# A change to a kernel

A Trainium2 kernel in raw Bass. Each change is traced through the code before it is run; then its result is given, and at the end why.

## The inputs

From the reference program:

~~~python
kernel_name = 'mk_cond_seq_d2_seqx_r2_1e7950'
~~~

The reference program's inputs, by name, type and shape:

~~~text
x: float32 [32, 128, 512]
cond_2048: float32 [32, 1024]
mask_BxS_ff1: float32 [32, 128]
mask_BxSx1_fk1: float32 [32, 128, 1]
L0_cond_norm_w: float32 [512]
L0_cond_norm_b: float32 [512]
L0_cond_q_w: float32 [512, 512]
L0_cond_q_b: float32 [512]
L0_cond_k_w: float32 [512, 512]
L0_cond_k_b: float32 [512]
L0_cond_v_w: float32 [512, 512]
L0_cond_v_b: float32 [512]
L0_cond_emb_w: float32 [1024, 1024]
L0_cond_emb_b: float32 [1024]
L0_cond_sb_norm_w: float32 [512]
L0_cond_sb_norm_b: float32 [512]
L0_cond_out_w: float32 [512, 512]
L0_cond_out_b: float32 [512]
L1_cond_ln_w: float32 [512]
L1_cond_ln_b: float32 [512]
L1_cond_Wq: float32 [512, 512]
L1_cond_bq: float32 [512]
L1_cond_Wk: float32 [512, 512]
L1_cond_bk: float32 [512]
L1_cond_Wv: float32 [512, 512]
L1_cond_bv: float32 [512]
L1_cond_W_emb: float32 [1024, 1024]
L1_cond_b_emb: float32 [1024]
L1_cond_ln2_w: float32 [512]
L1_cond_ln2_b: float32 [512]
L1_cond_W_out: float32 [512, 512]
L1_cond_b_out: float32 [512]
~~~

## The kernel

This version passes the check below. Parts that the changes do not touch are left out, as marked.

~~~python
from contextlib import ExitStack
import concourse.bass as bass
from concourse import mybir
F32 = mybir.dt.float32
F32R = mybir.dt.float32r
BF16 = mybir.dt.bfloat16
ALU = mybir.AluOpType
ACT = mybir.ActivationFunctionType
AX = mybir.AxisListType
P = 128
GROUP = 2
EPS = 1e-5
MASKED = -1000000.0
PART_ROWS = (0, 32, 64)
class At:
    def __init__(self, reg, const):
        self.reg, self.const = reg, const
    def __add__(self, n):
        return At(self.reg, self.const + n)
    def value(self):
        return self.const if self.reg is None else self.reg + self.const
# ... lines 22 to 24 left out
        self.sem, self.earlier = sem, earlier
def done(stage, at):
    if at.reg is None and at.const < 0:
        return stage.always
    return stage.sem, (at + (1 + stage.earlier)).value()
def landed(stage, group, slot=0):
# ... lines 31 to 33 left out
def upto(stage, value):
    return stage.sem, stage.earlier + value
def build(nc, t, out):
    B, T, D = t["x"].shape
    TE = t["cond_2048"].shape[1]
    C = D // P
# ... lines 40 to 42 left out
    layers = [
        dict(H=16, nw=t["L0_cond_norm_w"], nb=t["L0_cond_norm_b"],
             W=[t["L0_cond_q_w"], t["L0_cond_k_w"], t["L0_cond_v_w"], t["L0_cond_out_w"]],
# ... lines 46 to 48 left out
        dict(H=8, nw=t["L1_cond_ln_w"], nb=t["L1_cond_ln_b"],
             W=[t["L1_cond_Wq"], t["L1_cond_Wk"], t["L1_cond_Wv"], t["L1_cond_W_out"]],
# ... lines 51 to 54 left out
    H0, H1 = layers[0]["H"], layers[1]["H"]
    DH0, DH1 = D // H0, D // H1
    HC0 = P // DH0
    WQ, WK, WV, WO = range(4)
    mask_bias = nc.dram_tensor("mask_bias", [B, P], F32, kind="Internal").ap()
    middle = nc.dram_tensor("between_layers", [B, T, D], F32, kind="Internal").ap()
    with ExitStack() as ctx:
        def sb(name, shape, dt=F32):
            return ctx.enter_context(nc.sbuf_tensor(name, shape, dt))
        def sem(name):
# ... lines 65 to 72 stand in the diff
        film_a = sb("film_a", [P, C, B])
        film_b = sb("film_b", [P, C, B])
# ... lines 75 to 83 left out
        ident = sb("ident", [P, P])
# ... lines 85 to 87 left out
        xn = sb("xn", [P, 2, D])
        stat = sb("stat", [P, 2, 2, 16])
        xt_hi = sb("xt_hi", [P, 2, C, N], F32R)
        xt_lo = sb("xt_lo", [P, 2, C, N], F32R)
        q_t = sb("q_t", [P, 2, C * N])
# ... lines 93 to 102 stand in the diff
        norm_b_wide = y_t[:].rearrange("p (c n) -> p c n", c=C)
        y_s = sb("y_s", [P, D])
        yn = sb("yn", [P, 2, D])
        z_a = sb("z_a", [P, D])
        z_s = sb("z_s", [P, 2, D])
        th = sb("th", [P, D])
        s_s = th
        s_hi = sb("s_hi", [P, 2, D], F32R)
        s_lo = sb("s_lo", [P, 2, D], F32R)
# ... lines 112 to 126 stand in the diff
        kv_blocks = [per_seq[:, 2 * GROUP + b, :] for b in range(GROUP)]
        k_max = sb("k_max", [P, 2, 2 * GROUP])
# ... lines 129 to 137 left out
        cond_in = sem("cond_in")
# ... lines 139 to 142 left out
        def stages(names, earlier=0):
            return {n: Stage(sem(n), earlier) for n in names.split()}
# ... lines 145 to 151 stand in the diff
        SETUP[f"w_in{WO}"] = 32
        STAGES = ("stats aggr rstd_a rstd_b neg_mean xn_full xn_turned xt_high xt_low "
# ... lines 154 to 168 stand in the diff
            S[l] |= {n: [Stage(v, B * l) for v in places] for n, places in moved.items()}
        src = [t["x"], middle]
# ... lines 171 to 197 left out
            step(None, None, None, at(G) + (-1), 1)
        def sequence(dram, at):
# ... lines 200 to 205 stand in the diff
            else:
                v = tile[:, :, bass.ds(at.value(), 1)]
# ... lines 208 to 210 left out
        def _(sp):
            for l, L in enumerate(layers):
                s, bk = S[l], BANKS[l]
                if l == 1:
                    sp.wait_ge(finished[0], 4)
                def load_weight(l, j):
                    sp.dma_start(raw[j], layers[l]["W"][j].rearrange("(c p) n -> p c n", p=P)
                                 ).then_inc(S[l][f"w_in{j}"].sem, 16)
# ... lines 219 to 227 left out
                def load_output():
                    rows = layers[l]["W"][WO].rearrange("(i c p) n -> i p c n", i=2, p=P)
                    for i in range(2):
                        sp.dma_start(raw_out[i], rows[i]).then_inc(s[f"w_in{WO}"].sem, 16)
# ... lines 232 to 235 left out
                def load_emb(k):
                    sp.dma_start(emb_ring[:, k % 4], L["ew"][k * P:(k + 1) * P, :]
                                 ).then_inc(s[f"emb_in{k % 4}"].sem, 16)
                def weights():
                    if l == 0:
# ... lines 241 to 247 stand in the diff
                        sp.dma_start(x_out[h * B:(h + 1) * B, 0, :],
                                     L["eb"][h * D:(h + 1) * D].rearrange("(o n) -> o n", o=1).broadcast_to([B, D])
# ... lines 250 to 253 left out
                    if l == 0:
                        sp.wait_ge(*upto(s["mask_dve"], 2))
                        sp.dma_start(mask_bias, mask_tmp[:, 1, :]).then_inc(s["mask_saved"].sem, 16)
                def ahead():
                    sp.wait_ge(*upto(S[1]["mask_dve"], 6))
                    for j, row in enumerate(PART_ROWS):
                        sp.dma_start(mask_wide[row:row + 1, :].rearrange("o (b n) -> o b n", b=B),
                                     mask_parts[:, j, :]).then_inc(S[1]["mask_moved"].sem, 16)
                def film():
                    for k in range(4, KE):
                        sp.wait_ge(*upto(s["emb_pe"], k - 3))
                        load_emb(k)
                    sp.wait_ge(*upto(s["emb_dve"], 2))
                def projected():
                    sp.wait_ge(*done(s["xn_full"], At(None, B - 1)))
                    sp.wait_ge(*done(s["stats"], At(None, B - 1)))
                    sp.wait_ge(*landed(s["stored"], At(None, 0), 0))
                    sp.wait_ge(*landed(s["stored"], At(None, 0), 1))
                    for b in range(GROUP):
                        sp.dma_start(x_in[:, b, :], middle[b]).then_inc(S[1]["x_in_full"][b].sem, 16)
                    sp.wait_ge(*upto(s["mask_col_ready"], 1))
                    sp.dma_start(mask_rows[:], layers[1]["mask"]).then_inc(S[1]["mask_in"].sem, 16)
# ... lines 276 to 285 stand in the diff
                        sp.wait_ge(*done(s["stats"], f + (b - 2)))
                        sp.dma_start(x_in[:, b, :], sequence(src[l], f + b)).then_inc(s["x_in_full"][b].sem, 16)
                def load_mask(f):
                    sp.wait_ge(*upto(s["mask_saved"], 16))
                    for b in range(GROUP):
                        sp.wait_ge(*done(s["masked3"], f + (b - 2)))
# ... lines 292 to 297 left out
                def load_back(k):
                    for b in range(GROUP):
                        sp.wait_ge(*landed(s["stored"], k + (-GROUP), b))
                        sp.dma_start(x_res[:, b, :], sequence(src[l], k + b)).then_inc(s["res_in"][b].sem, 16)
                def store(at, b):
                    sp.wait_ge(*done(s["o_out"], at))
                    sp.dma_start(sequence(dst[l], at), x_out[:, b, :]).then_inc(s["stored"][b].sem, 16)
# ... lines 305 to 326 left out
        def _(pool):
            pool.memset(ident[:], 0.0).then_inc(once, 1)
# ... lines 329 to 339 left out
            pool.tensor_tensor(pick[:], ident[:, 0:2 * B], ident[:, 2 * B:4 * B], ALU.add).then_inc(once, 1)
            pool.wait_ge(once, 7)
            pool.memset(k_max[:], 0.0).then_inc(consts, 1)
            for l, L in enumerate(layers):
                s, bk = S[l], BANKS[l]
# ... lines 345 to 366 stand in the diff
                def rsqrt_norm(b, which, mv, a_in, rs, nm, full, src_ap, dst_ap, at, dst_free):
                    v = stat[:, which, b, :]
# ... lines 369 to 371 left out
                    pool.tensor_scalar(v[:, 10:11], v[:, 6:7], -1.0, None, ALU.mult).then_inc(s[nm].sem, 1)
# ... lines 373 to 400 left out
                def add_shift(k, b):
                    pool.wait_ge(*done(s["z_a_full"], k + b))
                    pool.wait_ge(*done(s["s_full"], k + (b - 2)))
                    pool.tensor_tensor(chunks(z_s[:, b, :]), chunks(z_a[:]), film_of(film_b, k + b), ALU.add
                                       ).then_inc(s["z_full"].sem, 1)
# ... lines 406 to 409 left out
                def step(n, f, k, late, slot):
                    if k:
                        residual(k, 0)
                    if l == 0:
                        if n:
                            norm1(n, 0)
# ... lines 416 to 425 stand in the diff
                        if k:
                            add_shift(k, 1)
# ... lines 428 to 446 left out
                if l == 0:
                    pool.wait_ge(*done(s["z_full"], At(None, B - 1)))
                    pool.drain().then_inc(finished[0], 1)
        @block.scalar
        def _(act):
            act.wait_ge(consts, 1)
            for l, L in enumerate(layers):
# ... lines 454 to 456 left out
                def high_parts(l):
                    act.wait_ge(*upto(S[l]["norm_in"], 16 * 2))
                    for j in range(3):
                        act.wait_ge(*upto(S[l][f"w_in{j}"], 16))
                        for c in range(C):
                            last = act.activation(w_hi[:, j, c], raw[j][:, c], ACT.Identity, scale=col[:, NW, c:c + 1])
                        last.then_inc(S[l]["w_high"].sem, 1)
                def weights():
                    if l == 0:
# ... lines 466 to 472 stand in the diff
                    for n in ("ready_dve", "ready_pool", "ready_pe"):
                        act.wait_ge(*upto(s[n], 1))
                    act.wait_ge(*upto(s[f"w_in{WO}"], 32))
                    for i in range(2):
                        last = act.activation(w_hi[:, WO, 2 * i:2 * i + 2], raw_out[i], ACT.Copy, scale=0.5)
                    last.then_inc(s["w_high"].sem, 1)
# ... lines 479 to 485 stand in the diff
                    act.activation(xt_hi[:, slot, :, b * P:(b + 1) * P], chunks(bank[bk["X"][b]][:]), ACT.Copy
                                   ).then_inc(s["xt_high"].sem, 1)
                def q_out(f, slot, pair):
# ... lines 489 to 532 stand in the diff
                    act.wait_ge(*done(s["z_full"], k + b))
                    act.wait_ge(*done(s["s_low"], k + (b - 1)))
                    act.wait_ge(*done(s["s_high"], k + (b - 1)))
                    act.activation(th[:], z_s[:, b, :], ACT.Tanh, scale=0.5).then_inc(s["tanh_full"].sem, 1)
                def s_high(k, b):
                    act.wait_ge(*done(s["s_full"], k + b))
                    act.wait_ge(*done(s["o_pe"], k + (b - 2)))
                    act.activation(s_hi[:, b, :], s_s[:], ACT.Copy).then_inc(s["s_high"].sem, 1)
                def k_bias(f, slot, pair):
                    act.wait_ge(*done(s["ka_pe" if pair == 0 else "kb_pe"], f))
                    src_bank = bank[bk["K"][pair]][:].rearrange("p (c n) -> p c n", c=2)
                    act.wait_ge(*done(s[f"ksub{pair}"], f + (-GROUP)))
                    kt = k_tmp[:, pair, :].rearrange("p (c n) -> p c n", c=2)
                    for j in range(2):
                        c = 2 * pair + j
                        last = act.activation(kt[:, j, :], src_bank[:, j, :], ACT.Identity,
                                              bias=col[:, KB, c:c + 1])
                    last.then_inc(s[f"kbias{pair}"].sem, GROUP)
                def k_exps(f, slot, pair):
                    act.wait_ge(*done(s[f"ksub{pair}"], f))
                    v = k_exp[:, slot, pair * D:(pair + 1) * D]
                    act.activation(v, v, ACT.Exp).then_inc(s[f"kexp{pair}"].sem, GROUP)
                def q_exps(f, slot, b):
                    act.wait_ge(*done(s["qsub"], f + b))
                    v = q_exp[:, slot, b, :]
                    act.activation(v, v, ACT.Exp).then_inc(s["qexp"].sem, 1)
                def kt_out(k, b):
                    act.wait_ge(*done(s["kt_pe"], k + b))
                    act.wait_ge(*done(s["att_pe"], k + (b - GROUP)))
                    act.activation(k_tok[b], bank[bk["KT"][b]][:], ACT.Copy).then_inc(s["kt_out"].sem, 1)
                def qt_out(k, b):
                    act.wait_ge(*done(s["qt_pe"], k + b))
                    act.wait_ge(*done(s["y_pe"], k + (b - GROUP)))
                    act.activation(q_feat[b], bank[bk["QT"][b]][:], ACT.Copy).then_inc(s["qt_out"].sem, 1)
# ... lines 567 to 602 stand in the diff
                def step1(n, f, k, late, slot):
# ... lines 604 to 634 left out
        def _(dve):
            dve.wait_ge(consts, 1)
            for l, L in enumerate(layers):
# ... lines 638 to 640 left out
                def cut_mask(l):
                    dve.wait_ge(*upto(S[l]["mask_in"], 16))
                    md = S[l]["mask_dve"]
                    dve.tensor_scalar(mask_tmp[:, 0, :], mask_rows[:], -1.0, 1.0, ALU.mult, ALU.add).then_inc(md.sem, 1)
                    dve.wait_ge(*upto(md, 1))
                    dve.tensor_scalar(mask_tmp[:, 1, :], mask_tmp[:, 0, :], MASKED, None, ALU.mult).then_inc(md.sem, 1)
# ... lines 647 to 658 left out
                def mask_column():
                    dve.wait_ge(*upto(s["mask_pe"], 1))
                    dve.tensor_copy(mask_col[:], bank[bk["MASK"]][:, 0:B]).then_inc(s["mask_col_ready"].sem, 1)
# ... lines 662 to 668 stand in the diff
                def low_parts(l, some):
                    for j in some:
                        dve.wait_ge(*upto(S[l]["w_high"], j + 1))
                        for c in range(C):
                            last = dve.scalar_tensor_tensor(out=w_lo[:, j, c], in0=raw[j][:, c],
                                                            scalar=col[:, NW, c:c + 1], in1=w_hi[:, j, c].bitcast(F32),
                                                            op0=ALU.mult, op1=ALU.subtract)
                        last.then_inc(S[l]["w_split"].sem, 1)
                def weights():
# ... lines 678 to 684 left out
                    for j in range(3):
                        dve.wait_ge(*upto(s["bias_pe"], j + 1))
                        dve.tensor_tensor(bias_wide[:, j, :], bias_wide[:, j, :], bank[bk["BIAS"][j]][:], ALU.add
                                          ).then_inc(s["bias_dve"].sem, 1)
                    if l == 0:
                        dve.wait_ge(cond_pe, 1)
                        dve.tensor_copy(silu_cond[:].rearrange("p k b -> p (k b)"), bank[bk["TURNED"][1]][:, 0:KE * B]
                                        ).then_inc(cond_dve, 1)
                    for j in range(2):
                        dve.wait_ge(*upto(s["tr_pe"], j + 1))
                        dve.tensor_copy(col[:, QB + j, :], chunks(bank[bk["TURNED"][j]][:])[:, :, 0]
                                        ).then_inc(s["tr_dve"].sem, 1)
# ... lines 697 to 702 left out
                    for i in range(2):
                        some = slice(2 * i, 2 * i + 2)
# ... lines 705 to 707 left out
                    last.then_inc(s["w_split"].sem, 1)
                def film():
                    dve.wait_ge(*upto(s["emb_pe"], KE))
                    dve.tensor_tensor(yn[0:2 * B, 0, :], bank[bk["EMB"]][0:2 * B, :], x_out[0:2 * B, 0, :], ALU.add
                                      ).then_inc(s["emb_dve"].sem, 1)
                    dve.tensor_copy(yn[2 * B:4 * B, 0, :], bank[bk["EMB"]][2 * B:4 * B, :]).then_inc(s["emb_dve"].sem, 1)
# ... lines 714 to 719 left out
                    dve.tensor_copy(et.rearrange("p c b -> p (c b)"), bank[bk["FILM"]][:, 0:2 * C * B]).then_inc(fd.sem, 1)
# ... lines 721 to 729 left out
                    if l == 1:
                        dve.wait_ge(*upto(s["zeroed"], 1))
# ... lines 732 to 741 left out
                def xt_low(f, slot, b):
                    dve.wait_ge(*done(s["xt_high"], f + b))
                    hs = xt_hi[:, slot, :, b * P:(b + 1) * P]
                    dve.tensor_tensor(xt_lo[:, slot, :, b * P:(b + 1) * P], chunks(bank[bk["X"][b]][:]), hs.bitcast(F32),
                                      ALU.subtract).then_inc(s["xt_low"].sem, 1)
                def softmax(k, b, some):
                    if 0 in some:
                        dve.wait_ge(*landed(s["mask_row_in"], k, b))
# ... lines 750 to 764 stand in the diff
                        dve.wait_ge(*done(s[f"exp{c}"], k + b))
# ... lines 766 to 772 stand in the diff
                    dve.wait_ge(*done(s["y_pe"], k + b))
                    dve.wait_ge(*done(s["stats2"], k + (b - 1)))
                    dve.wait_ge(*done(s["yn_full"], k + (b - 1)))
                    if l == 0:
                        dve.wait_ge(*done(s["rec"], k + b))
# ... lines 778 to 782 left out
                    dve.tensor_tensor(hv(y_s[:]), hv(yb[:]),
                                      rc.rearrange("p (h o) -> p h o", o=1).broadcast_to([P, h, D // h]),
                                      ALU.mult).then_inc(s["y_norm"].sem, 1)
                    dve.wait_ge(*done(s["y_norm"], k + b))
                    moments(1, b, y_s[:], "stats2", "aggr2", k + b)
                def film_scale(k, b):
                    dve.wait_ge(*done(s["h_pe"], k + b))
                    dve.wait_ge(*done(s["z_full"], k + (b - 1)))
                    dve.tensor_tensor(chunks(z_a[:]), chunks(bank[bk["H"][b]][:]), film_of(film_a, k + b), ALU.mult
                                      ).then_inc(s["z_a_full"].sem, 1)
# ... lines 793 to 798 left out
                def s_low_part(k, b):
                    dve.wait_ge(*done(s["s_high"], k + b))
                    dve.wait_ge(*done(s["o_pe"], k + (b - 2)))
                    dve.tensor_tensor(s_lo[:, b, :], s_s[:], s_hi[:, b, :].bitcast(F32), ALU.subtract
                                      ).then_inc(s["s_low"].sem, 1)
# ... lines 804 to 806 left out
                    dve.tensor_tensor(x_out[:, b, :], bank[bk["O"][b]][:], x_res[:, b, :], ALU.add
                                      ).then_inc(s["o_out"].sem, 1)
# ... lines 809 to 833 left out
                    dve.tensor_tensor(q_tmp, bank[bk["Q"][b]][:], bias_wide[:, WQ, :], ALU.add).then_inc(s["q_add"].sem, 1)
                def q_soft(f, slot, b):
                    dve.wait_ge(*done(s["q_add"], f + b))
                    qv = q_tmp.rearrange("p (h e) -> p h e", h=H1)
# ... lines 838 to 852 left out
                def kv_out(k, kslot, b):
                    dve.wait_ge(*done(s["att_pe"], k + b))
                    dve.wait_ge(*done(s["y_pe"], k + (b - GROUP)))
                    dve.wait_ge(*done(s["krec"], k))
                    for h in range(2):
                        q2 = slice(DH1 * h, DH1 * (h + 1))
                        rc = k_rec[q2, kslot].rearrange("p a (j g) -> p (a j) g", g=GROUP)[:, :, b:b + 1]
                        last = dve.tensor_tensor(chunks(kv_blocks[b])[q2, :, q2], chunks(bank[bk["KV"][b]][:])[q2, :, q2],
# ... lines 861 to 905 stand in the diff
                    if k:
# ... lines 907 to 955 left out
                                    ).then_inc(S[l]["beta_wide"].sem, 1)
# ... lines 957 to 967 left out
        def _(pe):
            pe.wait_ge(consts, 1)
            for l, L in enumerate(layers):
# ... lines 971 to 981 left out
                        last.then_inc(S[l]["bias_pe"].sem, 1)
                def embed(some):
                    if 0 in some:
                        claim(bk["EMB"])
                    for k in some:
                        pe.wait_ge(*upto(s[f"emb_in{k % 4}"], 16 * (k // 4 + 1)))
                        for h in range(2):
                            q = (2 * (k % 2) + h) * B
                            last = pe.matmul(bank[bk["EMB"]][q:q + B, :], silu_cond[:, k, :],
                                             emb_ring[:, k % 4, h * D:(h + 1) * D], start=(k < 2), stop=(k >= KE - 2),
                                             tile_position=(0, q))
# ... lines 993 to 995 left out
                    pe.transpose(bank[bk["MASK"]][:, 0:B], mask_rows[:], ident[0:B, 0:B]).then_inc(s["mask_pe"].sem, 1)
# ... lines 997 to 1030 left out
                def claim(b, *readers):
                    for sm, at in before.get(b, ()):
                        pe.wait_ge(*done(s[sm], at))
                    before[b] = readers
# ... lines 1035 to 1044 left out
                def project(f, slot, w, pair, to, sm, reader, masked=False):
                    claim(to, (reader, f))
                    pe.wait_ge(*done(s["xt_low"], f + (GROUP - 1)))
                    for j in range(2):
                        c = 2 * pair + j
                        o = bank[to][:, j * N:(j + 1) * N]
                        if masked:
                            cols = (mask_wide[:, f.const * P:f.const * P + N] if f.reg is None
                                    else mask_wide[:, bass.ds(f.value() * P, N)])
                            pe.matmul(o, ones_parts[:], cols, start=True, stop=False)
                        for kc in range(C):
                            last = three(o, w_hi[:, w, kc, c * P:(c + 1) * P], w_lo[:, w, kc, c * P:(c + 1) * P],
                                         xt_hi[:, slot, kc, :], xt_lo[:, slot, kc, :],
                                         kc == 0 and not masked, kc == C - 1)
                    last.then_inc(s[sm].sem, GROUP)
# ... lines 1060 to 1064 left out
                    last.then_inc(s[sm].sem, 1)
                def values(f, slot, b):
# ... lines 1067 to 1101 stand in the diff
                    for c in range(C):
                        last = pe.transpose(bank[bk["Y"][b]][:, c * P:(c + 1) * P], y_t[:, c * P:(c + 1) * P], ident[:])
                    last.then_inc(s["y_pe"].sem, 1)
                def turn_yn(k, b):
                    claim(bk["H"][b], ("z_a_full", k + b))
                    pe.wait_ge(*done(s["yn_full"], k + b))
                    for c in range(C):
                        last = pe.transpose(bank[bk["H"][b]][:, c * P:(c + 1) * P], yn[:, b, c * P:(c + 1) * P], ident[:])
                    last.then_inc(s["h_pe"].sem, 1)
# ... lines 1111 to 1117 left out
                def turn_k(k, kslot, b):
# ... lines 1119 to 1121 left out
                    kv = k_exp[:, kslot, :].rearrange("p (c g n) -> p c g n", c=C, g=GROUP)
# ... lines 1123 to 1131 left out
                def keys_values(k, kslot, b):
# ... lines 1133 to 1138 left out
                    last.then_inc(s["att_pe"].sem, 1)
                def query(k, b):
# ... lines 1141 to 1143 left out
                    for c in range(C):
                        last = pe.matmul(bank[bk["Y"][b]][:, c * P:(c + 1) * P], q_feat[b][:, c * P:(c + 1) * P],
                                         kv_blocks[b][:, c * P:(c + 1) * P], start=True, stop=True)
                    last.then_inc(s["y_pe"].sem, 1)
                def step0(n, f, k, late, slot):
                    if k:
# ... lines 1150 to 1185 stand in the diff
                def step1(n, f, k, late, slot):
                    if k:
# ... lines 1188 to 1245 left out
~~~

## The check

Each version is built for the chip and then run in the instruction-level simulator with its race detector on. The run must end, and the outputs must be finite and agree with the reference within bounds. A version can fail by a data race, a semaphore race, a deadlock, NaN or inf, wrong values, a read of memory that it has not written, or a refusal by the build. The simulator fills memory that was never written with NaN and refuses most reads of bytes that still belong to an earlier tile.

## Change 1, to the kernel above

~~~diff
--- before.py
+++ after.py
@@ -65,8 +65,8 @@
             return ctx.enter_context(nc.semaphore(name))
         w_hi = sb("w_hi", [P, 4, C, D], F32R)
         w_lo = sb("w_lo", [P, 4, C, D], F32R)
-        k_blocks = sb("k_blocks", [P, 2, C, GROUP, HC0, P])
-        k_quarters = k_blocks[:].rearrange("p a b c d e -> p (a b c d e)").rearrange("p (w n) -> p w n", w=4)
+        room = sb("room", [P, 4, C * D])
+        k_t = room[:, 0, :].rearrange("p (s n) -> p s n", s=2)
         col = sb("col", [P, 6, C])
         NW, NBI, W2, B2, QB, KB = range(6)
         bias_wide = sb("bias_wide", [P, 4, D])
@@ -93,10 +93,10 @@
         v_s = sb("v_s", [P, 2, GROUP, D])
         prob = sb("prob", [P, 2, H0, P])
         emb_ring = prob[:].rearrange("p a h n -> p (a h n)").rearrange("p (k n) -> p k n", k=4)
-        raw = [k_quarters[:, 1 + j].rearrange("p (c n) -> p c n", c=C) for j in range(3)]
+        raw = [room[:, 1 + j].rearrange("p (c n) -> p c n", c=C) for j in range(3)]
         raw_out = [q_t[:, 1, :].rearrange("p (c n) -> p c n", c=C // 2), v_s[:, 1]]
-        prob_t = sb("prob_t", [P, 2, D])
-        row_max = sb("row_max", [P, 2, H0])
+        prob_t = room[:, 3, :].rearrange("p (g n) -> p g n", g=HC0)
+        cond_rows = v_s[0:B, 0].rearrange("p a b -> p (a b)")
         row_sum = sb("row_sum", [P, 2, H0])
         neg_max = sb("neg_max", [P, 2, H0])
         y_t = sb("y_t", [P, D])
@@ -112,15 +112,14 @@
         x_res = sb("x_res", [P, 2, D])
         x_out = x_res
         bank = [ctx.enter_context(nc.psum_tensor(f"bank{i}", [P, D], F32)) for i in range(8)]
-        BANKS = [dict(BIAS=(0, 1, 2), TURNED=(3, 6), MASK=7, EMB=7, FILM=3, X=(5, 4), Q=(6, 2), K=(0, 1), V=(3, 4), PV=(6, 7), Y=(2, 0), H=(6, 6), O=(7, 7)),
+        BANKS = [dict(BIAS=(0, 1, 2), TURNED=(3, 6), MASK=7, EMB=7, FILM=3, X=(5, 4), PT=(4, 5), Q=(6, 7), K=(0, 1), V=(3, 2), PV=(7, 7), Y=(2, 0), H=(6, 7), O=(6, 6)),
                  dict(BIAS=(2, 4, 5), TURNED=(6, 2), MASK=7, EMB=3, FILM=2, X=(0, 1), K=(6, 7), V=(0, 6), Q=(2, 4), KT=(2, 4), QT=(3, 3), KV=(4, 4), Y=(5, 1), H=(3, 7), O=(5, 7))]
         def chunks(ap):
             return ap.rearrange("p (c n) -> p c n", c=C)
         k_exp = q_t
-        q_exp = k_blocks[:, 0].rearrange("p a b c d -> p (a b c d)")[:, 0:2 * GROUP * D] \
-            .rearrange("p (s b d) -> p s b d", s=2, b=GROUP)
-        k_tmp = k_blocks[:, 1].rearrange("p a b c d -> p (a b c d)")[:, 0:2 * D].rearrange("p (s d) -> p s d", s=2)
-        q_tmp = k_blocks[:, 1].rearrange("p a b c d -> p (a b c d)")[:, 2 * D:3 * D]
+        q_exp = room[:, 0, :].rearrange("p (s b d) -> p s b d", s=2, b=GROUP)
+        k_tmp = room[:, 2, 0:2 * D].rearrange("p (s d) -> p s d", s=2)
+        q_tmp = room[:, 2, 2 * D:3 * D]
         per_seq = prob[:].rearrange("p a h n -> p (a h n)").rearrange("p (j d) -> p j d", d=D)
         k_tok = [per_seq[:, b, :] for b in range(GROUP)]
         q_feat = [per_seq[:, GROUP + b, :] for b in range(GROUP)]
@@ -145,7 +144,7 @@
         def counted_on(these, earlier):
             return {n: Stage(v.sem, earlier) for n, v in these.items()}
         SETUP = dict(norm_in=16 * 2, par_in=16 * 8, mask_in=16, mask_moved=16 * len(PART_ROWS), mask_saved=16, mask_dve=6, mask_pe=1, mask_col_ready=1,
-                     beta_wide=1, bias_pe=3, bias_dve=3, w_high=4, w_split=4, zeroed=3,
+                     beta_wide=1, bias_pe=3, bias_dve=3, w_high=4, w_split=4, zeroed=1,
                      tr_pe=2, tr_dve=2, emb_pe=KE, emb_dve=2, film_pe=1, film_dve=4,
                      ready_dve=1, ready_act=1, ready_pool=1, ready_pe=1)
         SETUP |= {f"w_in{j}": 16 for j in range(4)} | {f"emb_in{k}": 16 * KE // 4 for k in range(4)}
@@ -154,15 +153,15 @@
                   "pa_pe pb_pe pa_out pb_out ka_pe kb_pe ka_out kb_out v_pe v_add v_mask mask_now "
                   "y_norm stats2 aggr2 rstd2_a rstd2_b neg_mean2 yn_full h_pe z_a_full z_full tanh_full s_full "
                   "s_high s_low o_pe o_out res_full y_pe")
-        only0 = ("s_pe0 s_pe1 s_pe2 s_pe3 masked0 masked1 masked2 masked3 smax0 smax1 smax2 smax3 neg0 neg1 neg2 neg3 exp0 exp1 exp2 exp3 "
-                 "rec pt_pe0 pt_pe1 pt_pe2 pt_pe3 pt_out0 pt_out1 pt_out2 pt_out3 pv0 pv1 pv2 pv3 "
+        only0 = ("s_pe masked0 masked1 masked2 masked3 neg0 neg1 neg2 neg3 exp0 exp1 exp2 exp3 "
+                 "rec pt_pe0 pt_pe1 pt_pe2 pt_pe3 pt_out0 pt_out1 pt_out2 pt_out3 pv "
                  "pv_out")
         only1 = ("kt_pe qt_pe kt_out qt_out att_pe att_out kbias0 kbias1 kmax0 kmax1 ksub0 ksub1 kexp0 kexp1 ksum0 ksum1 krec "
                  "q_pe q_add qmax qsub qexp qsum qrec")
         both = stages(STAGES)
         moved = {n: [sem(f"{n}{b}") for b in range(GROUP)] for n in ("x_in_full", "res_in", "stored", "mask_row_in")}
         setup = [{n: Stage(sem(n), 0) for n in SETUP}]
-        first_counts = SETUP | dict(mask_dve=2, mask_moved=0)
+        first_counts = SETUP | dict(mask_dve=2, mask_moved=0, zeroed=0)
         setup.append({n: Stage(v.sem, first_counts[n]) for n, v in setup[0].items()})
         S = [setup[0] | both | stages(only0), setup[1] | counted_on(both, B) | stages(only1)]
         for l in range(2):
@@ -200,6 +199,8 @@
             if at.reg is None:
                 return dram[at.const]
             return dram[bass.ds(at.value(), 1)].rearrange("o t d -> (o t) d")
+        def chunk_of(g, r):
+            return (r - g) % HC0
         def film_of(tile, at):
             if at.reg is None:
                 v = tile[:, :, at.const:at.const + 1]
@@ -241,7 +242,7 @@
                         sp.dma_start(mask_rows[:], L["mask"]).then_inc(s["mask_in"].sem, 16)
                         for j in range(3):
                             load_weight(0, j)
-                        sp.dma_start(prob_t[0:B, :, :].rearrange("p a b -> p (a b)"), t["cond_2048"]).then_inc(cond_in, 16)
+                        sp.dma_start(cond_rows, t["cond_2048"]).then_inc(cond_in, 16)
                         load_parameters(0)
                     load_bias(l, WO)
                     for h in range(2):
@@ -276,10 +277,12 @@
                     sp.wait_ge(*done(s["v_add"], At(None, B - 1)))
                     load_parameters(1)
                 def next_weights():
-                    sp.wait_ge(*done(s["s_pe3"], At(None, B - 1)))
+                    sp.wait_ge(*done(s["s_pe"], At(None, B - 1)))
                     load_norm(1)
-                    for j in range(3):
+                    for j in range(2):
                         load_weight(1, j)
+                    sp.wait_ge(*done(s["pv"], At(None, B - 1)))
+                    load_weight(1, 2)
                 def load_front(f):
                     for b in range(GROUP):
                         sp.wait_ge(*done(s["xn_full"], f + (b - 2)))
@@ -345,22 +348,13 @@
                 if l == 1:
                     pool.wait_ge(finished[0], 4)
                 def weights():
-                    if l == 0:
-                        pool.memset(k_quarters[:, 0], 0.0).then_inc(s["zeroed"].sem, 1)
-                        pool.wait_ge(*upto(s["w_split"], 1))
-                        pool.wait_ge(*upto(s["w_high"], 1))
-                        pool.wait_ge(*upto(s["bias_pe"], 1))
-                        pool.memset(k_quarters[:, 1], 0.0).then_inc(s["zeroed"].sem, 1)
-                        pool.wait_ge(*upto(s["zeroed"], 2))
                     pool.wait_ge(*upto(s["mask_col_ready"], 1))
                     pool.wait_ge(*upto(s["par_in"], 16 * 8))
                     pool.drain().then_inc(s["ready_pool"].sem, 1)
                     for n in ("ready_dve", "ready_act", "ready_pe"):
                         pool.wait_ge(*upto(s[n], 1))
                 def film():
-                    if l == 0:
-                        pool.memset(k_quarters[:, 2:4], 0.0).then_inc(s["zeroed"].sem, 1)
-                    else:
+                    if l == 1:
                         pool.wait_ge(*upto(s["emb_pe"], KE))
                         pool.memset(per_seq[:, 2 * GROUP:3 * GROUP, :], 0.0).then_inc(s["zeroed"].sem, 1)
                     pool.wait_ge(*upto(s["film_dve"], 4))
@@ -416,10 +410,10 @@
                             norm1(n, 1)
                         if k:
                             norm2(k, 0)
+                            add_shift(k, 0)
                         if f:
                             v_mask(f, slot, 0)
                         if k:
-                            add_shift(k, 0)
                             norm2(k, 1)
                         if f:
                             v_mask(f, slot, 1)
@@ -466,7 +460,7 @@
                         high_parts(0)
                     if l == 0:
                         act.wait_ge(cond_in, 16)
-                        act.activation(z_s[0:B].rearrange("p a n -> p (a n)"), prob_t[0:B].rearrange("p a n -> p (a n)"),
+                        act.activation(z_s[0:B].rearrange("p a n -> p (a n)"), cond_rows,
                                        ACT.Tanh, scale=0.5).then_inc(cond_act, 1)
                     act.wait_ge(*upto(s["w_high"], 3))
                     act.drain().then_inc(s["ready_act"].sem, 1)
@@ -479,7 +473,8 @@
                 def film():
                     act.wait_ge(*upto(s["emb_pe"], KE))
                     act.wait_ge(*upto(s["w_split"], 4))
-                    act.wait_ge(*upto(s["zeroed"], 3 if l == 0 else 1))
+                    if l == 1:
+                        act.wait_ge(*upto(s["zeroed"], 1))
                 def xt_high(f, slot, b):
                     act.wait_ge(*done(s["xn_turned"], f + b))
                     act.wait_ge(*done(s["pb_pe" if l == 0 else "q_pe"], f + (-GROUP - 1)))
@@ -489,44 +484,39 @@
                     act.wait_ge(*done(s["pa_pe" if pair == 0 else "pb_pe"], f))
                     src_bank = bank[bk["Q"][pair]][:].rearrange("p (c n) -> p c n", c=2)
                     if pair == 0:
-                        act.wait_ge(*done(s["s_pe3"], f + (-GROUP - 1)))
+                        act.wait_ge(*done(s["s_pe"], f + (-GROUP - 1)))
                     qv = q_t[:, slot, :].rearrange("p (c n) -> p c n", c=C)
                     for j in range(2):
                         c = 2 * pair + j
                         last = act.activation(qv[:, c, :], src_bank[:, j, :], ACT.Identity,
                                               bias=col[:, QB, c:c + 1])
                     last.then_inc(s["pa_out" if pair == 0 else "pb_out"].sem, GROUP)
-                def k_out(f, slot, pair, some=(0, 1)):
+                def k_out(f, slot, pair):
                     act.wait_ge(*done(s["ka_pe" if pair == 0 else "kb_pe"], f))
                     if pair == 0:
-                        act.wait_ge(*done(s["s_pe3"], f + (-GROUP - 1)))
-                    src_bank = bank[bk["K"][pair]][:].rearrange("p (c b n) -> p c b n", c=2, b=GROUP)
-                    for j in some:
+                        act.wait_ge(*done(s["s_pe"], f + (-GROUP - 1)))
+                    src_bank = bank[bk["K"][pair]][:].rearrange("p (c n) -> p c n", c=2)
+                    kv = k_t[:, slot, :].rearrange("p (c n) -> p c n", c=C)
+                    for j in range(2):
                         c = 2 * pair + j
-                        for r in range(HC0):
-                            rows = slice(DH0 * r, DH0 * (r + 1))
-                            last = act.activation(k_blocks[rows, slot, c, :, r, :], src_bank[rows, j], ACT.Identity,
-                                                  bias=col[rows, KB, c:c + 1])
-                    if 1 in some:
-                        last.then_inc(s["ka_out" if pair == 0 else "kb_out"].sem, GROUP)
+                        last = act.activation(kv[:, c, :], src_bank[:, j, :], ACT.Identity, bias=col[:, KB, c:c + 1])
+                    last.then_inc(s["ka_out" if pair == 0 else "kb_out"].sem, GROUP)
                 def exps(k, b, some):
                     act.wait_ge(*done(s["rec"], k + (b - 2)))
-                    for c in some:
-                        act.wait_ge(*done(s[f"neg{c}"], k + b))
-                        for h in range(HC0 * c, HC0 * (c + 1)):
-                            last = act.activation(prob[:, b, h, :], prob[:, b, h, :], ACT.Exp, bias=neg_max[:, b, h:h + 1],
+                    for g in some:
+                        act.wait_ge(*done(s[f"neg{g}"], k + b))
+                        for r in range(HC0):
+                            i, h = HC0 * g + r, HC0 * chunk_of(g, r) + r
+                            last = act.activation(prob[:, b, i, :], prob[:, b, i, :], ACT.Exp, bias=neg_max[:, b, i:i + 1],
                                                   accum_out=row_sum[:, b, h:h + 1])
-                        last.then_inc(s[f"exp{c}"].sem, 1)
+                        last.then_inc(s[f"exp{g}"].sem, 1)
                 def prob_turned(k, b, some):
-                    for c in some:
-                        act.wait_ge(*done(s[f"pt_pe{c}"], k + b))
-                        if c >= 2:
-                            act.wait_ge(*done(s[f"pv{c - 2}"], k + b))
-                        else:
-                            act.wait_ge(*done(s[f"pv{c + 2}"], k + (b - 1)))
-                        act.activation(prob_t[:, c % 2, :], bank[4 + c % 2][:], ACT.Copy).then_inc(s[f"pt_out{c}"].sem, 1)
+                    act.wait_ge(*done(s["pv"], k + (b - 1)))
+                    for g in some:
+                        act.wait_ge(*done(s[f"pt_pe{g}"], k + b))
+                        act.activation(prob_t[:, g, :], bank[bk["PT"][g % 2]][:], ACT.Copy).then_inc(s[f"pt_out{g}"].sem, 1)
                 def y_t_out(k, b):
-                    act.wait_ge(*done(s["pv3"], k + b))
+                    act.wait_ge(*done(s["pv"], k + b))
                     act.wait_ge(*done(s["y_pe"], k + (b - 1)))
                     act.activation(y_t[:], bank[bk["PV"][b]][:], ACT.Copy).then_inc(s["pv_out"].sem, 1)
                 def tanh(k, b):
@@ -567,36 +557,36 @@
                 def step0(n, f, k, late, slot):
                     if late:
                         tanh(late + (-1), 1)
+                    if k:
+                        exps(k, 0, (0,))
+                    if late:
                         s_high(late + (-1), 1)
-                    if k:
-                        exps(k, 0, range(C))
                     if f:
                         q_out(f, slot, 0)
                     if k:
+                        exps(k, 0, (1, 2))
+                    if f:
+                        q_out(f, slot, 1)
+                    if k:
+                        prob_turned(k, 0, (0,))
+                        exps(k, 0, (3,))
+                        prob_turned(k, 0, (1,))
                         exps(k, 1, (0,))
-                        prob_turned(k, 0, (0, 1))
+                        prob_turned(k, 0, (2, 3))
                         exps(k, 1, (1,))
-                        prob_turned(k, 0, (2, 3))
+                    if f:
+                        k_out(f, slot, 0)
+                    if k:
                         y_t_out(k, 0)
+                        prob_turned(k, 1, (0, 1))
                         exps(k, 1, (2, 3))
-                        prob_turned(k, 1, (0, 1))
-                    if f:
-                        k_out(f, slot, 0, (0,))
+                    if f:
+                        k_out(f, slot, 1)
                     if k:
                         prob_turned(k, 1, (2, 3))
+                        tanh(k, 0)
+                        s_high(k, 0)
                         y_t_out(k, 1)
-                    if f:
-                        k_out(f, slot, 0, (1,))
-                    if k:
-                        tanh(k, 0)
-                    if f:
-                        k_out(f, slot, 1, (0,))
-                    if k:
-                        s_high(k, 0)
-                    if f:
-                        k_out(f, slot, 1, (1,))
-                    if f:
-                        q_out(f, slot, 1)
                     if n:
                         xt_high(n, 1 - slot, 0)
                         xt_high(n, 1 - slot, 1)
@@ -662,7 +652,7 @@
                 def condition():
                     flat = lambda v: v[0:B].rearrange("p a n -> p (a n)")
                     dve.wait_ge(cond_act, 1)
-                    dve.scalar_tensor_tensor(out=flat(yn[:]), in0=flat(z_s[:]), scalar=1.0, in1=flat(prob_t[:]),
+                    dve.scalar_tensor_tensor(out=flat(yn[:]), in0=flat(z_s[:]), scalar=1.0, in1=cond_rows,
                                              op0=ALU.add, op1=ALU.mult).then_inc(cond_dve, 1)
                     dve.wait_ge(cond_dve, 1)
                     dve.tensor_scalar(flat(z_s[:]), flat(yn[:]), 0.5, None, ALU.mult).then_inc(cond_dve, 1)
@@ -750,15 +740,12 @@
                     row = mask_row[:, b, :].rearrange("p (o n) -> p o n", o=1).broadcast_to([P, HC0, P])
                     for c in some:
                         heads = slice(HC0 * c, HC0 * (c + 1))
-                        dve.wait_ge(*done(s[f"s_pe{c}"], k + b))
+                        dve.wait_ge(*done(s["s_pe"], k + b))
                         dve.wait_ge(*done(s[f"pt_pe{c}"], k + (b - 2)))
                         dve.tensor_tensor(prob[:, b, heads, :], bank[c][:].rearrange("p (r n) -> p r n", r=HC0), row,
                                           ALU.add).then_inc(s[f"masked{c}"].sem, 1)
                         dve.wait_ge(*done(s[f"masked{c}"], k + b))
-                        dve.tensor_reduce(row_max[:, b, heads], prob[:, b, heads, :], AX.X, ALU.max
-                                          ).then_inc(s[f"smax{c}"].sem, 1)
-                        dve.wait_ge(*done(s[f"smax{c}"], k + b))
-                        dve.tensor_scalar(neg_max[:, b, heads], row_max[:, b, heads], -1.0, None, ALU.mult
+                        dve.tensor_reduce(neg_max[:, b, heads], prob[:, b, heads, :], AX.X, ALU.max, negate=True
                                           ).then_inc(s[f"neg{c}"].sem, 1)
                 def sums_inverse(k, b):
                     for c in range(C):
@@ -766,7 +753,7 @@
                     dve.reciprocal(rec0[:, b, :], row_sum[:, b, :]).then_inc(s["rec"].sem, 1)
                 def v_add(f, slot, b):
                     dve.wait_ge(*done(s["v_pe"], f + b))
-                    dve.wait_ge(*done(s["pv3" if l == 0 else "att_pe"], f + (b - 2 * GROUP)))
+                    dve.wait_ge(*done(s["pv" if l == 0 else "att_pe"], f + (b - 2 * GROUP)))
                     vb = bank[bk["V"][b]]
                     dve.tensor_tensor(v_s[:, slot, b, :], vb[:], bias_wide[:, WV, :], ALU.add).then_inc(s["v_add"].sem, 1)
                 def y_norm(k, kslot, b):
@@ -861,45 +848,45 @@
                                                  rc.broadcast_to([DH1, C, DH1]), ALU.mult)
                     last.then_inc(s["att_out"].sem, 1)
                 def step0(n, f, k, late, slot):
-                    if k:
-                        softmax(k, 0, (0,))
+                    if late:
+                        film_scale(late + (-1), 1)
+                    if k:
+                        softmax(k, 0, (0, 1))
                     if late:
                         silu(late + (-1), 1)
                     if k:
-                        softmax(k, 0, (1,))
+                        softmax(k, 0, (2,))
                     if late:
                         s_low_part(late + (-1), 1)
                         if not k:
                             low_parts(1, (0, 1))
                     if k:
-                        softmax(k, 0, (2, 3))
+                        softmax(k, 0, (3,))
+                        softmax(k, 1, range(C))
                     if late:
                         output(late, 1)
                     if k:
-                        softmax(k, 1, range(C))
                         sums_inverse(k, 0)
                     if n:
                         stats1(n, 0)
                         stats1(n, 1)
                     if k:
-                        sums_inverse(k, 1)
                         y_norm(k, 1 - slot, 0)
-                    if f:
-                        v_add(f, slot, 0)
-                    if k:
                         film_scale(k, 0)
                         silu(k, 0)
                     if f:
-                        v_add(f, slot, 1)
-                    if k:
+                        v_add(f, slot, 0)
+                    if k:
+                        s_low_part(k, 0)
+                        sums_inverse(k, 1)
                         y_norm(k, 1 - slot, 1)
-                        s_low_part(k, 0)
                     if n:
                         xt_low(n, 1 - slot, 0)
                         xt_low(n, 1 - slot, 1)
+                    if f:
+                        v_add(f, slot, 1)
                     if k:
                         output(k, 0)
-                        film_scale(k, 1)
                 def step1(n, f, k, late, slot):
                     if late:
                         output(late, 1)
@@ -1067,35 +1054,39 @@
                     project_rows(f, slot, b, WV, bk["V"][b], "v_pe", "v_add")
                 def scores(k, kslot, b):
                     qv = q_t[:, kslot, :].rearrange("p (c n) -> p c n", c=C)
+                    kv = k_t[:, kslot, :].rearrange("p (c n) -> p c n", c=C)
                     if b == 0:
                         for n in ("pa_out", "pb_out", "ka_out", "kb_out"):
                             pe.wait_ge(*done(s[n], k))
+                    for g in range(HC0):
+                        claim(g, (f"masked{g}", k + b))
                     for c in range(C):
-                        claim(c, (f"masked{c}", k + b))
-                        o = bank[c][:].rearrange("p (r n) -> p r n", r=HC0)
-                        pe.matmul(o, qv[:, c, b * P:(b + 1) * P], k_blocks[:, kslot, c, b], start=True, stop=True
-                                  ).then_inc(s[f"s_pe{c}"].sem, 1)
-                def turn_probs(k, b, c):
-                    pe.wait_ge(*done(s[f"exp{c}"], k + b))
-                    claim(4 + c % 2, (f"pt_out{c}", k + b))
-                    for r in range(HC0):
-                        last = pe.transpose(bank[4 + c % 2][:, r * P:(r + 1) * P], prob[:, b, 4 * c + r, :], ident[:])
-                    last.then_inc(s[f"pt_pe{c}"].sem, 1)
-                def weigh(k, kslot, b, between):
+                        for r in range(HC0):
+                            g = (r - c) % HC0
+                            rows = slice(DH0 * r, DH0 * (r + 1))
+                            last = pe.matmul(bank[g][:, r * P:(r + 1) * P], qv[rows, c, b * P:(b + 1) * P],
+                                             kv[rows, c, b * P:(b + 1) * P], start=True, stop=True,
+                                             tile_position=(DH0 * r, 0))
+                    last.then_inc(s["s_pe"].sem, 1)
+                def turn_probs(k, b, some):
+                    for g in some:
+                        pe.wait_ge(*done(s[f"exp{g}"], k + b))
+                        claim(bk["PT"][g % 2], (f"pt_out{g}", k + b))
+                        for r in range(HC0):
+                            last = pe.transpose(bank[bk["PT"][g % 2]][:, r * P:(r + 1) * P], prob[:, b, HC0 * g + r, :], ident[:])
+                        last.then_inc(s[f"pt_pe{g}"].sem, 1)
+                def weigh(k, kslot, b):
                     claim(bk["PV"][b], ("pv_out", k + b))
                     pe.wait_ge(*done(s["v_mask"], k + b))
-                    for c in range(C):
-                        pe.wait_ge(*done(s[f"pt_out{c}"], k + b))
+                    for g in range(HC0):
+                        pe.wait_ge(*done(s[f"pt_out{g}"], k + b))
                         for r in range(HC0):
+                            c = chunk_of(g, r)
                             h = HC0 * c + r
                             last = pe.matmul(bank[bk["PV"][b]][DH0 * r:DH0 * (r + 1), c * P:(c + 1) * P],
-                                             v_s[:, kslot, b, h * DH0:(h + 1) * DH0], prob_t[:, c % 2, r * P:(r + 1) * P],
+                                             v_s[:, kslot, b, h * DH0:(h + 1) * DH0], prob_t[:, g, r * P:(r + 1) * P],
                                              start=True, stop=True, tile_position=(0, DH0 * r))
-                        last.then_inc(s[f"pv{c}"].sem, 1)
-                        if c + 2 < C:
-                            turn_probs(k, b, c + 2)
-                        if c == C - 2:
-                            between()
+                    last.then_inc(s["pv"].sem, 1)
                 def y_rows(k, b):
                     claim(bk["Y"][b], ("y_norm", k + b))
                     pe.wait_ge(*done(s["pv_out"], k + b))
@@ -1150,36 +1141,38 @@
                         scores(k, 1 - slot, 0)
                     if f:
                         project(f, slot, WQ, 0, bk["Q"][0], "pa_pe", "pa_out")
+                        project(f, slot, WQ, 1, bk["Q"][1], "pb_pe", "pb_out")
+                    if k:
+                        scores(k, 1 - slot, 1)
+                        turn_probs(k, 0, (0, 1))
                     if late:
                         output(late, 1)
                     if k:
-                        scores(k, 1 - slot, 1)
-                        turn_probs(k, 0, 0)
-                        turn_probs(k, 0, 1)
+                        turn_probs(k, 0, (2, 3))
                     if f:
                         project(f, slot, WK, 0, bk["K"][0], "ka_pe", "ka_out")
                         if not k:
                             embed(range(4))
                     if k:
-                        weigh(k, 1 - slot, 0, lambda: turn_probs(k, 1, 0))
+                        weigh(k, 1 - slot, 0)
+                        turn_probs(k, 1, (0, 1))
+                        y_rows(k, 0)
                     if f:
                         project(f, slot, WK, 1, bk["K"][1], "kb_pe", "kb_out")
                     if k:
-                        turn_probs(k, 1, 1)
-                        y_rows(k, 0)
+                        turn_probs(k, 1, (2, 3))
+                        turn_yn(k, 0)
                     if f:
                         values(f, slot, 0)
                     if k:
-                        weigh(k, 1 - slot, 1, lambda: turn_yn(k, 0))
-                    if f:
-                        values(f, slot, 1)
-                    if k:
-                        y_rows(k, 1)
-                    if f:
-                        project(f, slot, WQ, 1, bk["Q"][1], "pb_pe", "pb_out")
+                        weigh(k, 1 - slot, 1)
                     if n:
                         turn(n, 0)
                         turn(n, 1)
+                    if k:
+                        y_rows(k, 1)
+                    if f:
+                        values(f, slot, 1)
                     if k:
                         output(k, 0)
                         turn_yn(k, 1)
~~~

### Trace

1. Hunks in order.
- Buffers: `k_blocks`, `prob_t` and `row_max` give way to `room` [P,4,2048]. `k_t` and `q_exp` are quarter 0, `raw[j]` quarters 1 to 3, `prob_t` quarter 3, `k_tmp`/`q_tmp` quarter 2, `cond_rows` is `v_s[0:B,0]`.
- `BANKS[0]`: PT=(4,5), Q=(6,7), V=(3,2), PV=(7,7), H=(6,7), O=(6,6).
- Semaphores: `s_pe0..3` become `s_pe`, `pv0..3` become `pv`, `smax*` go, `zeroed` counts 1 and 0.
- `chunk_of` is new. SP: `cond_in` target, and `next_weights` with a `pv` wait.
- Pool: memsets removed, `add_shift(k,0)` earlier. ACT: `k_out`, `exps`, `prob_turned`, `step0`. DVE: `negate=True`, `step0`, `film_scale(.,1)` moved to the next step. PE: row-tiled `scores`, `turn_probs`, `weigh`, `step0`.

2. Shapes. D=512, C=4, HC0=4, DH0=32, N=256. `embed` puts outputs at q=(2*(k%2)+h)*B, which fits B=32. `k_t` is 2×1024=2048 floats, one quarter. `prob_t` is 4×512=2048. `k_tmp` takes 1024 and `q_tmp` 512 of quarter 2, the same offsets as before. `room` has 8192 floats, as `k_blocks` had, so space falls. `cond_rows` holds 1024 floats, as the old `prob_t` did.

3. Are heads permuted consistently? `scores` writes g=(r-c)%4; `chunk_of(g,r)`=(r-g)%4 inverts it. For c=1, r=0: g=3, column block 0, so i=12. In `exps`, g=3, r=0 gives chunk (0-3)%4=1, h=4, and the sum goes to `row_sum[...,4]`. `weigh` with g=3, r=0 takes c=1, h=4 and writes rows 0:32, columns 128:256. The middle case c=2, r=1 gives g=3 and returns chunk 2; the last, c=3, r=3, gives g=0 and chunk 3. `neg_max` is indexed by i on both sides, and the mask row is common to all heads. The layout closes.

4. Does the lost zero padding matter? `k_blocks` needed zeros because K was 128. Now `kv[rows,c,...]` and `qv[rows,c,...]` both start at partition 32r with K=32, matching `tile_position=(DH0*r,0)`. `k_out` writes all of `k_t[:,slot]`. Nothing unwritten is read. The removed pool waits on `w_split`, `w_high` and `bias_pe` protected only the memset over raw weights. `negate=True` must mean minus the maximum; its definition is not printed, and the name fits the removed multiply by -1.

5. Can row tiles collide in PSUM? The order is c=0: banks 0,1,2,3; c=1: banks 3,0,1,2. Bank 3 receives row tile 3, then row tile 0, on adjacent instructions with no wait. The Trainium skill's PSUM page says different row tiles must not access one bank at the same time and reports a collision for overlapping writes. The TensorE page says matmuls start and end in program order, but tiles in different row groups overlap. Row tile 0 of c=1 must follow row tile 0 of c=0, yet row tile 3 started a few ns later, so a short overlap is conceivable on silicon. The columns (3 and 0) are disjoint and every matmul has `start=True`, so no values depend on the order. Whether the simulator reports such a pair is not shown. This remains an open risk.

6. Is `prob_t` reused safely? `prob_turned` waits `pv` at k+b-1 before any of its four blocks. `weigh` waits `pt_out{g}` for each g and increments `pv` on its last matmul; matmuls complete in order. Closed. In the PT banks, g=2 claims bank 4 with reader `pt_out0`, and g=3 claims bank 5 with `pt_out1`.

7. Is `xt_hi` protected now that `pb_pe` comes before the K and V projections? `xt_high(n)` waits `pb_pe` at n-3, which no longer covers `values`. It also waits `xn_turned` at n+b. PE issues `turn(n,.)` in the step with f=n-2, after all of group n-4's projections in the step before. In-order matmul completion orders those reads before the write. Closed.

8. Bank 7 at the start: `project(f,WQ,1)` writes it, then `embed` claims it and waits `pb_out`, which ACT reaches directly without k. Bank 7 is untouched for the rest of that step. The next writer after all of `embed`'s products is `WQ1` of the following step; the DVE reads of EMB end at `emb_dve`, which fills the `yn` that film must read. The PE film lines are left out; their own data dependence needs that wait.

9. Steady state, k=K, f=K+2. `scores(K,0)` claims 0 (`y_norm` K-1), 1 (`kb_out`), 2 and 3 (`v_add`), all from the previous step. `WQ0` claims 6 after `o_out`(K-2). `WQ1` claims 7 after `z_a_full`(K-1), now the first DVE operation of this step. That one needs `h_pe`(K-1), issued at the end of the previous PE step. Pool `add_shift(.,1)` then gives `z_full`, ACT tanh runs, `exps(k,0,(0,))` needs from this step only `neg0`, and `silu`, `s_high`, `s_low_part` follow. No cycle.

10. Second half. `turn_probs` 2 and 3 need `pt_out0`, `exp3` and `pt_out1`, in ACT's order. `WK0` claims bank 0 after `masked0`(K+1), before `output(late)` on DVE. `weigh(K,0)` claims 7 after `pb_out`. `y_rows(K,0)` needs `pv_out`(K), which ACT reaches after `k_out(f,0)`; `ka_pe` was issued before. `turn_yn(K,0)` claims 6 after `o_out`(K-1). `film_scale(K,0)`, pool `add_shift(k,0)`, tanh, `silu` and `s_high` precede `y_t_out(k,1)`, while `weigh(k,1)` needs none of the latter. `y_rows(k,1)` claims 0 after `ka_out`; `values(f,1)` claims 2 after `y_norm`(K); `turn_yn(k,1)` claims 7 after `pv_out`(K+1). All producers precede their waiters.

11. The last trips. The final late step runs `film_scale` for sequence 31, so no increment is lost. `low_parts(1,(0,1))` needs `w_in0` and `w_in1`, which need only `s_pe`. `raw[2]` waits for `pv` of 31, the last reader of quarter 3. Could that SP wait block `load_back(k)`, which pool `residual(k,0)` may need before `norm2`? It would if `next_weights` comes first; the SP call order is left out, so this is not decided.

12. Counters. In layer 1 `zeroed` waits 0+1 and pool increments once; layer 0 has no increment, and the ACT wait is now layer 1 only. `s_pe` and `pv` each rise by one per sequence, matching `done`. `cond_rows` is read by ACT, then by DVE after `cond_act`; DVE itself writes `v_s` slot 0 later, after its own wait on `cond_dve`, which that read raises. Closed.

13. Weighing. The printed claims and waits close, and the values follow the permutation. The riskiest new access is row-tiled `scores`, where `g = (r - c) % HC0` separates neighbouring tiles within one c but leaves adjacent bank-3 writes; a bank conflict report ranks first among possible failures, the hidden SP order second. Neither is established by the printed lines, so a pass is the forecast.

Verdict before the run: it passes the check (chance of passing: 66 in 100).

### Result

The version failed with a data race.

~~~text
PsumBankConflict: PSUM bank conflict (core 0): PE WRITE(bank3) and the earlier PE WRITE(bank3) both use PSUM bank 3, partitions 0-31, and nothing orders them: the earlier instruction is PE instruction #193 and engine PE is only synchronized with PE instructions through #189. PSUM collision: two Tensor Engine matmuls from different row tiles (stationary operands at SBUF partitions 96 and 0, tiling mode 32x128) write the same PSUM bank quadrant (partitions 0-127 and 0-127) without ordering. The PE array runs different row tiles of one tiling mode concurrently; on trn2 this is NRT error 1004 (PSUM_COLLISION) at 4 or more fp32 columns per matmul and silently wrong sums at 1-2 columns.
Prior Instruction I-4559 :  PE Matmult out=[dt.float32@bank3_set+384:[[512, 128], [1, 128]]] in=[dt.float32@room_set+786432:[[8192, 32], [1, 128]], dt.float32@q_t_set+196608:[[2048, 32], [1, 128]]] start_tensor_calc=True stop_tensor_calc=True tile_size=(32, 128) tile_position=(96, 0) 
Current Instruction I-4560 :  PE Matmult out=[dt.float32@bank3_set:[[512, 128], [1, 128]]] in=[dt.float32@room_set+256:[[8192, 32], [1, 128]], dt.float32@q_t_set+256:[[2048, 32], [1, 128]]] start_tensor_calc=True stop_tensor_calc=True tile_size=(32, 128) tile_position=(0, 0) 
~~~

## Trying a fix

Step 5 found this pair. Prior I-4559, PE instruction #193, is `c=0, r=3` (room offset 786432 = 96*8192); current I-4560 is `c=1, r=0` (room offset 256). `g = (r - c) % HC0` sends both to bank 3, with PE synchronized only through #189. Bank `r` for row tile `r` needs no wait; `exps` and `weigh` must follow.

~~~diff
--- before.py
+++ after.py
@@ -200,6 +200,4 @@
                 return dram[at.const]
             return dram[bass.ds(at.value(), 1)].rearrange("o t d -> (o t) d")
-        def chunk_of(g, r):
-            return (r - g) % HC0
         def film_of(tile, at):
             if at.reg is None:
@@ -506,6 +504,6 @@
                     for g in some:
                         act.wait_ge(*done(s[f"neg{g}"], k + b))
-                        for r in range(HC0):
-                            i, h = HC0 * g + r, HC0 * chunk_of(g, r) + r
+                        for c in range(C):
+                            i, h = HC0 * g + c, HC0 * c + g
                             last = act.activation(prob[:, b, i, :], prob[:, b, i, :], ACT.Exp, bias=neg_max[:, b, i:i + 1],
                                                   accum_out=row_sum[:, b, h:h + 1])
@@ -1063,7 +1061,6 @@
                     for c in range(C):
                         for r in range(HC0):
-                            g = (r - c) % HC0
                             rows = slice(DH0 * r, DH0 * (r + 1))
-                            last = pe.matmul(bank[g][:, r * P:(r + 1) * P], qv[rows, c, b * P:(b + 1) * P],
+                            last = pe.matmul(bank[r][:, c * P:(c + 1) * P], qv[rows, c, b * P:(b + 1) * P],
                                              kv[rows, c, b * P:(b + 1) * P], start=True, stop=True,
                                              tile_position=(DH0 * r, 0))
@@ -1081,10 +1078,9 @@
                     for g in range(HC0):
                         pe.wait_ge(*done(s[f"pt_out{g}"], k + b))
-                        for r in range(HC0):
-                            c = chunk_of(g, r)
-                            h = HC0 * c + r
-                            last = pe.matmul(bank[bk["PV"][b]][DH0 * r:DH0 * (r + 1), c * P:(c + 1) * P],
-                                             v_s[:, kslot, b, h * DH0:(h + 1) * DH0], prob_t[:, g, r * P:(r + 1) * P],
-                                             start=True, stop=True, tile_position=(0, DH0 * r))
+                        for c in range(C):
+                            h = HC0 * c + g
+                            last = pe.matmul(bank[bk["PV"][b]][DH0 * g:DH0 * (g + 1), c * P:(c + 1) * P],
+                                             v_s[:, kslot, b, h * DH0:(h + 1) * DH0], prob_t[:, g, c * P:(c + 1) * P],
+                                             start=True, stop=True, tile_position=(0, DH0 * g))
                     last.then_inc(s["pv"].sem, 1)
                 def y_rows(k, b):
~~~

Within one `scores` call each bank now receives only one row tile, at four disjoint column blocks, and the claims separate one call from the next. Slot `HC0 * g + c` holds head `HC0 * c + g` from `scores` through `weigh`, so sums and output rows keep their head order. No count or size changes. The SP order around `next_weights`, which is not printed, and later bank reuse could still hide a second fault; a pass is more likely. Chance of passing: 80 in 100.

The patched version passed the check.

The run confirms that one row tile per bank in `scores`, with `exps` and `weigh` reindexed to match, passes the check; the patched version was not run on a chip. It is a cure, with no wait added. It gives up the diagonal head layout: within one `g`, `weigh` now keeps to one column tile where neighbouring matmuls used to alternate.

## Why change 1 failed

The Trainium skill's PSUM page decides the case: two row tiles of one tiling mode must not write one bank × quadrant at once, even at disjoint columns. Before the change, `scores` issued one full-height matmul per bank, with its own `claim`, so `scores` had no row tiles to overlap. A chip would be harmed: each matmul has 128 fp32 columns, and that page gives measured error 1004 from 4 columns up. This kernel on a chip: not run.

The trace in hindsight. Step 5 had the exact pair and then left it as "an open risk". It granted only that "a short overlap is conceivable", and weighed the disjoint columns and `start=True` as if this were a question of values. Matmuls that complete in program order still overlap across row groups, with starts about 4 ns apart. The PSUM page's measured error for two row tiles in one bank × quadrant settled the chip's side before the run.

Step 13 undercounted by naming only "adjacent bank-3 writes". At c=1 to c=2 the adjacent pair is in bank 2, since (3-1)%4 = 2 and (0-2)%4 = 2. At c=2 to c=3 it is in bank 1. The patch removes all three pairs through the same line.

The head permutation in step 3 recounts correctly, but a consistent layout says nothing of which tiles meet in a bank. The SP order that step 11 left undecided is not touched by the patch, and the patched version passed the check.

To carry over. When full-height matmuls are split into row tiles, list the whole (row tile, bank) sequence, the boundaries of the outer loop included: two row tiles of one tiling mode that write one PSUM bank × quadrant can collide when nothing keeps them apart in time, even at disjoint columns and with in-order matmuls.
